# A change to a kernel

A Trainium2 kernel in raw Bass. Each change is traced through the code before it is run; then its result is given, and at the end why.

## The inputs

From the reference program:

~~~python
kernel_name = 'mk_perceiver_d1_seqx_r4_9c0083'
~~~

The reference program's inputs, by name, type and shape:

~~~text
x: float32 [2, 256, 256]
ctx_1024: float32 [2, 4096, 256]
L0_xattn_w_q: float32 [256, 1024]
L0_xattn_w_k: float32 [256, 1024]
L0_xattn_w_v: float32 [256, 1024]
L0_xattn_w_o: float32 [1024, 256]
L0_attn_Wq: float32 [256, 1024]
L0_attn_Wkv: float32 [256, 2048]
L0_attn_Wo: float32 [1024, 256]
L0_attn_pre_proj: float32 [16, 16]
L0_attn_post_proj: float32 [16, 16]
L0_attn_mem_k: float32 [16, 16, 64]
L0_attn_mem_v: float32 [16, 16, 64]
L0_ffn_w_gate: float32 [768, 256]
L0_ffn_w_up: float32 [768, 256]
L0_ffn_w_down: float32 [256, 768]
~~~

## The kernel

This version passes the check below. Parts that the changes do not touch are left out, as marked.

~~~python
from contextlib import ExitStack
import concourse.bass as bass
from concourse import mybir
F32 = mybir.dt.float32
F32R = mybir.dt.float32r
ALU = mybir.AluOpType
ACT = mybir.ActivationFunctionType
X = mybir.AxisListType.X
P = 128
BATCH, SEQ, D = 2, 256, 256
CTX = 4096
HEADS, DH = 16, 64
INNER = HEADS * DH
TOK_TILES = BATCH * SEQ // P
QT = SEQ // P
DC = D // P
PAIRS = HEADS // 2
SCALE = DH ** -0.5
# ... lines 19 to 22 left out
    def sbuf(self, name, shape, dtype=F32):
        return self.stack.enter_context(self.nc.sbuf_tensor(name, shape, dtype))
    def psum(self, name, shape, dtype=F32):
        return self.stack.enter_context(self.nc.psum_tensor(name, shape, dtype))
    def sem(self, name):
        return self.stack.enter_context(self.nc.semaphore(name))
def wait_past(eng, sem, value):
    if not isinstance(value, int) or value > 0:
        eng.wait_ge(sem, value)
NORMALISED = 3 * TOK_TILES
def normalise_rows(dve, x, out, stats, moments, chain, inverse_std):
    n = 0
    for t in range(TOK_TILES):
        dve.bn_stats(stats[:, t, :], x[:, t, :]).then_inc(chain, 1)
    n += TOK_TILES
    dve.wait_ge(chain, n)
    for t in range(TOK_TILES):
        dve.bn_aggr(moments[:, t, :], stats[:, t, :]).then_inc(chain, 1)
    n += TOK_TILES
    dve.wait_ge(inverse_std, 3)
    for t in range(TOK_TILES):
        dve.tensor_scalar(out[:, t, :], x[:, t, :], moments[:, t, 0:1], moments[:, t, 1:2],
                          ALU.subtract, ALU.mult).then_inc(chain, 1)
    assert n + TOK_TILES == NORMALISED
def invert_std(pool, moments, power, chain, inverse_std):
    pool.memset(power[:, :], -0.5).then_inc(inverse_std, 1)
    pool.wait_ge(chain, 2 * TOK_TILES)
    pool.tensor_scalar(moments[:, :, 1], moments[:, :, 1], EPS, None, ALU.add).then_inc(inverse_std, 1)
    pool.wait_ge(inverse_std, 2)
    pool.tensor_tensor(moments[:, :, 1], moments[:, :, 1], power[:, :], ALU.pow).then_inc(inverse_std, 1)
def cross_attention(nc, x, ctx_in, w_q, w_k, w_v, w_o, x_res, ident):
    CHUNK = 512
    STEPS = CTX // CHUNK
    KT = CHUNK // P
    LOAD = 4
    LOADS = CTX // P // LOAD
# ... lines 59 to 64 stand in the diff
        ctx_rows = r.sbuf("ctx_rows", [P, LOAD, D])
        ctxT_hi = r.sbuf("ctxT_hi", [P, DC, CTX], F32R)
        ctxT_lo = r.sbuf("ctxT_lo", [P, DC, CTX], F32R)
        k_split = r.sbuf("k_split", [P, 2, CTX], F32R)
# ... lines 69 to 105 stand in the diff
        norm_chain = r.sem("norm_chain")
        inverse_std = r.sem("inverse_std")
        xT_made = r.sem("xT_made")
        xT_copied = r.sem("xT_copied")
        ctxT_made = r.sem("ctxT_made")
        ctx_high = r.sem("ctx_high")
# ... lines 112 to 126 stand in the diff
        max_done = r.sem("max_done")
        max_chain = r.sem("max_chain")
        maxT_made = r.sem("maxT_made")
        max_ready = r.sem("max_ready")
        scores_made = r.sem("scores_made")
        exp_done = r.sem("exp_done")
        sum_done = r.sem("sum_done")
        fold_done = r.sem("fold_done")
        pv_done = r.sem("pv_done")
        den_made = r.sem("den_made")
        recip_done = r.sem("recip_done")
# ... lines 138 to 152 stand in the diff
        def rows_of(n):
            slot = slot_of(n)[0]
            return ctx_rows[:, :, :] if slot == 0 else more_rows[slot - 1]
        def load_before(n):
# ... lines 157 to 167 stand in the diff
            act.wait_ge(ctxT_made, n + 1)
            for c, bank in enumerate(context_banks(n)):
                act.activation(ctxT_hi[:, c, n % LOADS * CHUNK:(n % LOADS + 1) * CHUNK], bank, ACT.Copy
                               ).then_inc(ctx_high, 1)
        def context_low(dve, n):
            keys = slice(n % LOADS * CHUNK, (n % LOADS + 1) * CHUNK)
            for c, bank in enumerate(context_banks(n)):
                dve.wait_ge(ctx_high, DC * n + c + 1)
# ... lines 176 to 215 stand in the diff
            pool.memset(neg_max[:, :, :], 0.0).then_inc(consts_ready, 1)
            pool.memset(ones[:, :], 1.0).then_inc(consts_ready, 1)
            pool.wait_ge(consts_ready, 2)
            pool.memset(k_ones[DH:P, A, :].bitcast(F32), 0.0).then_inc(consts_ready, 1)
            pool.wait_ge(consts_ready, 3)
            invert_std(pool, moments, power, norm_chain, inverse_std)
            pool.wait_ge(inverse_std, 3)
# ... lines 223 to 241 stand in the diff
        def _(act):
# ... lines 243 to 320 stand in the diff
                dve.wait_ge(recip_done, before + 1)
                wait_past(dve, y_made, before)
                dve.tensor_tensor(outT[:, :], out_ps[:, SEQ:2 * SEQ], recip, ALU.mult).then_inc(outT_ready, 1)
            def add_output(before, b):
                dve.wait_ge(y_made, before + 1)
                dst = x_res[:, b * QT:(b + 1) * QT, :]
# ... lines 327 to 403 stand in the diff
                    for c in range(DC):
                        last = pe.transpose(context_banks(n)[c][:, t * P:(t + 1) * P],
                                            rows_of(n)[:, t, c * P:(c + 1) * P], ident[:, :])
                last.then_inc(ctxT_made, 1)
            def transpose_x():
                pe.wait_ge(norm_chain, NORMALISED)
                for c in range(DC):
                    for t in range(TOK_TILES):
# ... lines 412 to 487 stand in the diff
                pe.wait_ge(outT_ready, it + 1)
                pe.wait_ge(wo_loaded, 16 * (it + 1))
                for qt in range(QT):
                    last = mm(out_ps[:, qt * D:(qt + 1) * D], outT[:, qt * P:(qt + 1) * P], wo_pair[:, :],
# ... lines 492 to 550 stand in the diff
MEM = 16
KEYS = MEM + SEQ
ROWS = P // HEADS
GPS = 2
STEP_ROWS = GPS * ROWS
SA_STEPS = SEQ // STEP_ROWS
RING = 3
LOW = -3.0e38
FF = 768
FC = FF // P
BLOCK = 32
NB = FF * D // P // BLOCK
W_MAX = 2.0 ** 3 - 1.0
ROUND = 1.5 * 2.0 ** 23
TINY = 1e-12
WT_BANKS = FF * D // P // 512
GATE, UP, DOWN = range(3)
W_OPS = 9
W_PARTS = 6
def load_ffn_weight(sp, dst, w, loaded):
    sp.dma_start(dst.rearrange("p (t i) -> p t i", t=w.shape[0] // P),
                 w.rearrange("(t p) i -> p t i", p=P)).then_inc(loaded, 16)
def quantise_weight(dve, part, w, scales, chain, done):
    blocks = [P, NB, BLOCK]
    w = w.rearrange("p (b k) -> p b k", k=BLOCK)
    top, bottom, scale, inverse = (scales[:, n, :] for n in range(4))
    if part == 0:
        dve.tensor_reduce(top, w, X, ALU.max).then_inc(chain, 1)
    elif part == 1:
        dve.tensor_reduce(bottom, w, X, ALU.min).then_inc(chain, 1)
    elif part == 2:
# ... lines 582 to 584 left out
        dve.tensor_scalar(scale, top, 1.0 / W_MAX, TINY, ALU.mult, ALU.max).then_inc(chain, 1)
        dve.wait_ge(chain, done + 4)
        dve.reciprocal(inverse, scale).then_inc(chain, 1)
    elif part == 3:
        dve.wait_ge(chain, done + 5)
        dve.tensor_tensor(w, w, inverse.unsqueeze(2).to_broadcast(blocks), ALU.mult).then_inc(chain, 1)
    elif part == 4:
        dve.wait_ge(chain, done + 6)
        dve.tensor_scalar(w, w, ROUND, ROUND, ALU.add, ALU.subtract).then_inc(chain, 1)
        dve.wait_ge(chain, done + 7)
        dve.tensor_scalar(w, w, W_MAX, -W_MAX - 1.0, ALU.min, ALU.max).then_inc(chain, 1)
    else:
        dve.wait_ge(chain, done + 8)
        dve.tensor_tensor(w, w, scale.unsqueeze(2).to_broadcast(blocks), ALU.mult).then_inc(chain, 1)
def transpose_weight(pe, w, row_tiles, k, out, ident):
    width = FF * D // P // row_tiles
    c, t = k // row_tiles, k % row_tiles
    return pe.transpose(out, w[:, t * width + c * P:t * width + (c + 1) * P], ident[:, :])
def self_attention(nc, w_q, w_kv, w_o, pre_proj, post_proj, mem_k, mem_v, w_gate, w_up, hidden_wT,
                   x_res, ident):
    with ExitStack() as stack:
        r = Resources(nc, stack)
        shared = r.sbuf("shared", [P, 3 * HEADS * P])
        wq_sb = shared[:, 0:DC * INNER].rearrange("p (c n) -> p c n", c=DC)
        wkv_sb = shared[:, DC * INNER:3 * DC * INNER].rearrange("p (c n) -> p c n", c=DC)
        mixed = [shared[:, 0:HEADS * SEQ].rearrange("p (k i) -> p k i", k=HEADS),
                 shared[:, HEADS * SEQ:].rearrange("p (k i) -> p k i", k=HEADS)]
# ... lines 612 to 617 left out
        xn = normed[:, 0:TOK_TILES * D].rearrange("p (t d) -> p t d", t=TOK_TILES)
        xnT = normed[:, TOK_TILES * D:].rearrange("p (c n) -> p c n", c=DC)
# ... lines 620 to 656 left out
        xT_made = r.sem("xT_made2")
        xT_copied = r.sem("xT_copied2")
# ... lines 659 to 673 left out
        exp_done = r.sem("exp_done2")
# ... lines 675 to 682 left out
        y_made = r.sem("y_made2")
        y_added = r.sem("y_added2")
# ... lines 685 to 687 left out
        NQK = 2 * PAIRS
# ... lines 689 to 709 left out
        def _(sp):
            sp.dma_start(wq_sb, w_q.rearrange("(c p) n -> p c n", p=P)).then_inc(wq_in, 16)
# ... lines 712 to 721 left out
            for b in range(BATCH):
                for t in range(QT):
                    if b > 0:
                        sp.wait_ge(mix_made, (b - 1) * SA_STEPS + (t + 1) * SA_STEPS // QT)
                    for h in range(HEADS):
                        n = (b * QT + t) * PAIRS + h // 2
                        sp.wait_ge(dots_copied[n % 2], n // 2 + 1)
                        keys = dot_keys(t)
# ... lines 730 to 755 left out
        def copy_projection(copy, n):
            kind, m = projections[n]
            src = projection_bank(n)
# ... lines 759 to 769 left out
        def copy_dots(eng, scaled_copy, n):
            t = n // PAIRS % QT
            pair = n % PAIRS
            keys = dot_keys(t)
# ... lines 774 to 784 left out
        def _(act):
# ... lines 786 to 793 left out
            def exponentials(n):
                keys = step_keys(n % SA_STEPS)
# ... lines 796 to 832 left out
        def _(dve):
# ... lines 834 to 870 left out
            def maximum(n):
                keys = step_keys(n % SA_STEPS)
# ... lines 873 to 925 left out
        def _(pe):
            mm = pe.matmul
# ... lines 928 to 941 left out
            def project(n):
# ... lines 943 to 948 left out
                if n >= 4:
                    back = 4 if n < NQK else 2
# ... lines 951 to 1061 left out
def gated_ffn(nc, w_down, hidden_wT, x_res, out, ident):
    A_MAX = 2.0 ** 15 - 1.0
    U_STEPS = 65536.0
    N = BATCH * SEQ
    TOP, BOTH, SCL, INV = FC, FC + 1, FC + 2, FC + 3
    with ExitStack() as stack:
# ... lines 1068 to 1071 left out
        xn = r.sbuf("xn3", [P, TOK_TILES, D])
# ... lines 1073 to 1106 left out
        y_made = r.sem("y_made3")
        y_added = r.sem("y_added3")
        stored = r.sem("stored")
        INPUT, GATES, UPS, GATED, PRODUCT = range(5)
        CHUNKS = [TOK_TILES * D // 512, FC, FC, FC, FC]
        BEFORE = [sum(CHUNKS[:n]) for n in range(6)]
        PIECES = [1, 3, 0, 3, TOK_TILES]
        PASSES = 3
# ... lines 1115 to 1346 left out
def kernel(**inputs):
# ... lines 1348 to 1353 left out
    for name in _INS:
        a = _np.ascontiguousarray(inputs[name])
        arrays[f"in_{name}_dram"] = a
        args.append(nc.dram_tensor(f"in_{name}_dram", a.shape, _mybir.dt.from_np(a.dtype), kind="ExternalInput").ap())
    for i, (shape, dtype) in enumerate(_OUTS):
        dt = _mybir.dt.from_np(_np.dtype(dtype))
        args.append(nc.dram_tensor(f"out_{i}_dram", shape, dt, kind="ExternalOutput").ap())
# ... lines 1361 to 1364 left out
~~~

## The check

Each version is built for the chip and then run in the instruction-level simulator with its race detector on. The run must end, and the outputs must be finite and agree with the reference within bounds. A version can fail by a data race, a semaphore race, a deadlock, NaN or inf, wrong values, a read of memory that it has not written, or a refusal by the build. The simulator fills memory that was never written with NaN and refuses most reads of bytes that still belong to an earlier tile.

## Change 1, to the kernel above

~~~diff
--- before.py
+++ after.py
@@ -59,6 +59,10 @@
     HALF = CTX // P // 2
     PAIR = 2 * DH
     V_TILES = HALF // STEPS
+    UNITS = 2 * STEPS
+    SUMS = UNITS - 1
+    RING_P = 4
+    LOOPED = 4
     A, B = 0, 1
     with ExitStack() as stack:
         r = Resources(nc, stack)
@@ -69,37 +73,38 @@
         k_ones = r.sbuf("k_ones", [P, 2, CTX], F32R)
         v_near = r.sbuf("v_near", [P, HALF, PAIR])
         v_far = r.sbuf("v_far", [P, 2, HALF, PAIR])
-        q_twice = r.sbuf("q_twice", [P, 2, SEQ], F32R)
-        q_low_max = r.sbuf("q_low_max", [P, 2, SEQ], F32R)
-        probs = r.sbuf("probs", [P, 2, 2, KT * SEQ])
-        more_rows = [probs[:, n, h, :].rearrange("p (t d) -> p t d", t=LOAD) for n in range(2) for h in range(2)]
-        prob_sum = r.sbuf("prob_sum", [P, 2, KT * SEQ])
-        xn = prob_sum[:, 0, :].rearrange("p (t d) -> p t d", t=TOK_TILES)
+        q_twice = r.sbuf("q_twice", [P, 2, 2, SEQ], F32R)
+        q_low_max = r.sbuf("q_low_max", [P, 2, 2, SEQ], F32R)
+        probs = r.sbuf("probs", [P, RING_P, 2, 2 * SEQ])
+        more_rows = [probs[:, n, :, :].rearrange("p a (t d) -> p (a t) d", d=D) for n in range(RING_P)]
+        k_staged_rows = [probs[:, n, 0, :] for n in range(2)]
+        prob_sum = r.sbuf("prob_sum", [P, 2, 2 * SEQ])
+        xn = prob_sum[:, :, :].rearrange("p a (t d) -> p (a t) d", d=D)
+        recip = prob_sum[:, 0, SEQ:2 * SEQ]
         xnT = r.sbuf("xnT", [P, DC, BATCH * SEQ])
         stats = r.sbuf("stats", [P, TOK_TILES, 6])
         moments = r.sbuf("moments", [P, TOK_TILES, 2])
         power = r.sbuf("power", [P, TOK_TILES])
-        w_raw = r.sbuf("w_raw", [P, DC, 4 * PAIR])
+        wkv_raw = r.sbuf("wkv_raw", [P, DC, 3 * PAIR])
         w_hi = r.sbuf("w_hi", [P, DC, 3 * PAIR], F32R)
         w_lo = r.sbuf("w_lo", [P, DC, 3 * PAIR], F32R)
-        wq_pair = r.sbuf("wq_pair", [P, DC, 2 * DH])
+        wq_pair = r.sbuf("wq_pair", [P, DC, PAIR])
         wo_pair = r.sbuf("wo_pair", [P, D])
         step_max = r.sbuf("step_max", [P, QT, 2, STEPS])
         row_max = r.sbuf("row_max", [P, QT, 2])
         neg_max = r.sbuf("neg_max", [P, QT, P])
-        k_staged_b = [prob_sum[DH:P, B, n * CHUNK:(n + 1) * CHUNK] for n in range(2)]
-        recip = prob_sum[:, A, 2 * SEQ:3 * SEQ]
         outT = r.sbuf("outT", [P, SEQ])
         ones = r.sbuf("ones", [P, DH])
         scores = [r.psum("scores_a", [P, 2, CHUNK]), r.psum("scores_b", [P, 2, CHUNK])]
         k_ps = [r.psum("k_ps0", [P, CHUNK]), r.psum("k_ps1", [P, CHUNK])]
         v_ps = r.psum("v_ps", [P, CHUNK])
         out_ps = r.psum("out_ps", [P, CHUNK])
-        flat_scores = [s[:, :, :].rearrange("p a b -> p (a b)") for s in scores]
+        q_ps = k_ps[1][:, 0:SEQ]
         x_loaded = r.sem("x_loaded")
         SLOTS = 1 + len(more_rows)
         ctx_loaded = [r.sem(f"ctx_loaded{slot}") for slot in range(SLOTS)]
-        w_loaded = r.sem("w_loaded")
+        wkv_loaded = r.sem("wkv_loaded")
+        wq_loaded = r.sem("wq_loaded")
         wo_loaded = r.sem("wo_loaded")
         ones_a = r.sem("ones_a")
         consts_ready = r.sem("consts_ready")
@@ -112,15 +117,14 @@
         ctx_low = r.sem("ctx_low")
         w_high = r.sem("w_high")
         w_low = r.sem("w_low")
-        wq_copied = r.sem("wq_copied")
         q_made = r.sem("q_made")
         q_high = r.sem("q_high")
         q_low = r.sem("q_low")
         k_made = r.sem("k_made")
         k_high = r.sem("k_high")
         k_staged = r.sem("k_staged")
-        k_low = [r.sem("k_low_a"), r.sem("k_low_b")]
-        k_copied = r.sem("k_copied")
+        k_low = r.sem("k_low")
+        k_copied = [r.sem(f"k_copied{j}") for j in range(STEPS)]
         v_made = r.sem("v_made")
         v_copied = r.sem("v_copied")
         pre_made = r.sem("pre_made")
@@ -138,15 +142,29 @@
         outT_ready = r.sem("outT_ready")
         y_made = r.sem("y_made")
         y_added = r.sem("y_added")
+        def is_first(n):
+            return isinstance(n, int) and n == 0
+        def is_last(i):
+            return isinstance(i, int) and i == PAIRS - 1
+        def next_pair(b, i):
+            if not is_last(i):
+                return b, i + 1
+            return (b + 1, 0) if b < BATCH - 1 else None
         def v_before(b, i):
             return b * (PAIRS + 1) * STEPS + (0 if is_first(i) else (i + 1) * STEPS)
-        def v_pieces(b, i, parity, j):
-            for_next = not (isinstance(i, int) and i == PAIRS - 1)
+        def v_pieces(i, parity, j):
             if is_first(i):
-                return [(2 * j, parity, for_next), (2 * j + 1, 1 - parity, False)]
-            return [(j, parity, for_next)]
-        def v_bank(m):
-            return (out_ps, v_ps)[m % 2]
+                return [(2 * j, parity, True), (2 * j + 1, 1 - parity, False)]
+            return [(j, parity, not is_last(i))]
+        def v_order(i, parity):
+            spots = {}
+            for j in range(STEPS):
+                at = min(j + 2, STEPS)
+                pieces = v_pieces(i, parity, j)
+                for n, (m, half, for_next) in enumerate(pieces):
+                    before = len(pieces) > 1 and n == 0
+                    spots.setdefault((at, before), []).append((j, m, half, for_next))
+            return spots
         def slot_of(n):
             slots = [m % SLOTS if m < LOADS else 0 for m in range(n + 1)]
             return slots[n], slots[:n].count(slots[n])
@@ -157,11 +175,12 @@
             return max(m for m in range(n) if slot_of(m)[0] == slot_of(n)[0])
         def pairs_of_batch(eng, b, body):
             body(b * PAIRS, b, 0, 0)
-            with eng.Fori(0, PAIRS // 2 - 1) as k:
+            with eng.Fori(0, LOOPED // 2) as k:
                 for parity in (1, 0):
                     i = k * 2 + (2 - parity)
                     body(b * PAIRS + i, b, i, parity)
-            body((b + 1) * PAIRS - 1, b, PAIRS - 1, 1)
+            for i in range(LOOPED + 1, PAIRS):
+                body(b * PAIRS + i, b, i, i % 2)
         def context_banks(n):
             return [k_ps[c][:, :] if n >= LOADS else scores[n % 2][:, c, :] for c in range(DC)]
         def context_high(act, n):
@@ -176,40 +195,55 @@
                 dve.tensor_tensor(ctxT_lo[:, c, keys], bank, ctxT_hi[:, c, keys].bitcast(F32), ALU.subtract
                                   ).then_inc(ctx_low, 1)
         def next_group(b, i, j):
-            last_pair = isinstance(i, int) and i == PAIRS - 1 and b < BATCH - 1
-            return (b + 1) * LOADS + j - 1 if last_pair and j > 0 else None
-        def is_first(it):
-            return isinstance(it, int) and it == 0
+            return (b + 1) * LOADS + j - 1 if is_last(i) and b < BATCH - 1 and j > 0 else None
         def last_batch(b, i):
             return b - 1 if is_first(i) else b
+        def chunk(j):
+            return slice(j * CHUNK, (j + 1) * CHUNK)
         x_tiles = x.rearrange("b (t p) d -> p (b t) d", p=P)
         ctx_tiles = ctx_in.rearrange("b (p t) d -> b p t d", p=P)
         block = stack.enter_context(nc.Block())
         @block.sync
         def _(sp):
-            def load_weights(i):
-                widths = (PAIR, PAIR, PAIR if isinstance(i, int) and i == PAIRS - 1 else 2 * PAIR)
-                for n, (w, width) in enumerate(zip((w_q, w_k, w_v), widths)):
-                    sp.dma_start(w_raw[:, :, n * PAIR:n * PAIR + width],
+            def load_kv(i):
+                for at, w, width in ((0, w_k, PAIR), (PAIR, w_v, PAIR if is_last(i) else 2 * PAIR)):
+                    sp.dma_start(wkv_raw[:, :, at:at + width],
                                  w[:, bass.ds(i * PAIR, width)].rearrange("(c p) n -> p c n", p=P)
-                                 ).then_inc(w_loaded, 16)
+                                 ).then_inc(wkv_loaded, 16)
+            def load_q(i):
+                sp.dma_start(wq_pair[:, :, :], w_q[:, bass.ds(i * PAIR, PAIR)].rearrange("(c p) n -> p c n", p=P)
+                             ).then_inc(wq_loaded, 16)
+            def load_context(n):
+                slot, before = slot_of(n)
+                if before > 0:
+                    sp.wait_ge(ctxT_made, load_before(n) + 1)
+                tiles = slice(n % LOADS * LOAD, (n % LOADS + 1) * LOAD)
+                sp.dma_start(rows_of(n), ctx_tiles[n // LOADS, :, tiles, :]).then_inc(ctx_loaded[slot], 16)
+            def body(it, b, i, parity):
+                following = next_pair(b, i)
+                for j in range(STEPS):
+                    sp.wait_ge(k_high, 2 * (STEPS * it + j) + 2)
+                    for h, half in ((A, slice(0, DH)), (B, slice(DH, P))):
+                        sp.dma_start(k_ones[half, h, chunk(j)].bitcast(F32), k_split[half, h, chunk(j)].bitcast(F32)
+                                     ).then_inc(k_copied[j], 16)
+                    if j == 0 and following is not None:
+                        sp.wait_ge(w_low, it + 1)
+                        load_kv(following[1])
+                        sp.wait_ge(q_made, it + 1)
+                        load_q(following[1])
+                    if j == 4:
+                        wait_past(sp, y_made, it)
+                        sp.dma_start(wo_pair[:, :], w_o[bass.ds(i * P, P), :]).then_inc(wo_loaded, 16)
             sp.dma_start(x_res[:, :, :], x_tiles).then_inc(x_loaded, 16)
+            for n in range(LOADS):
+                load_context(n)
+                if n == SLOTS - 1:
+                    load_kv(0)
+                    load_q(0)
             for b in range(BATCH):
-                for n in range(b * LOADS, (b + 1) * LOADS):
-                    slot, before = slot_of(n)
-                    if before > 0:
-                        sp.wait_ge(ctxT_made, load_before(n) + 1)
-                    tiles = slice(n % LOADS * LOAD, (n % LOADS + 1) * LOAD)
-                    sp.dma_start(rows_of(n), ctx_tiles[b, :, tiles, :]).then_inc(ctx_loaded[slot], 16)
-                    if n == SLOTS - 1:
-                        load_weights(0)
-                def body(it, b, i, parity):
-                    wait_past(sp, w_low, it)
-                    wait_past(sp, wq_copied, it)
-                    if not is_first(it):
-                        load_weights(i)
-                    wait_past(sp, y_made, it)
-                    sp.dma_start(wo_pair[:, :], w_o[bass.ds(i * P, P), :]).then_inc(wo_loaded, 16)
+                if b > 0:
+                    for n in range(b * LOADS, (b + 1) * LOADS):
+                        load_context(n)
                 pairs_of_batch(sp, b, body)
         @block.gpsimd
         def _(pool):
@@ -223,19 +257,23 @@
             pool.memset(k_ones[0:DH, B, :].bitcast(F32), 0.0).then_inc(consts_ready, 1)
             pool.wait_ge(consts_ready, 4)
             pool.memset(k_ones[0:1, B, :].bitcast(F32), 1.0).then_inc(consts_ready, 1)
+            def low_weights(it):
+                pool.wait_ge(w_high, it + 1)
+                pool.tensor_tensor(w_lo[:, :, :], wkv_raw[:, :, :], w_hi[:, :, :].bitcast(F32), ALU.subtract
+                                   ).then_inc(w_low, 1)
             def body(it, b, i, parity):
-                pool.wait_ge(w_high, it + 1)
-                pool.tensor_tensor(w_lo[:, :, :], w_raw[:, :, PAIR:], w_hi[:, :, :].bitcast(F32),
-                                   ALU.subtract).then_inc(w_low, 1)
-                pool.wait_ge(w_low, it + 1)
                 for j in range(STEPS):
-                    keys = slice(j * CHUNK, (j + 1) * CHUNK)
                     pool.wait_ge(k_staged, STEPS * it + j + 1)
                     pool.wait_ge(k_high, 2 * (STEPS * it + j) + 2)
-                    pool.tensor_tensor(k_split[0:DH, B, keys], k_staged_b[j % 2], k_split[DH:P, B, keys].bitcast(F32),
-                                       ALU.subtract).then_inc(k_low[B], 1)
-                pool.wait_ge(k_low[B], STEPS * (it + 1))
+                    staged = k_staged_rows[j % 2]
+                    pool.tensor_tensor(k_split[DH:P, A, chunk(j)], staged[0:DH],
+                                       k_split[0:DH, A, chunk(j)].bitcast(F32), ALU.subtract).then_inc(k_low, 1)
+                    pool.tensor_tensor(k_split[0:DH, B, chunk(j)], staged[DH:P],
+                                       k_split[DH:P, B, chunk(j)].bitcast(F32), ALU.subtract).then_inc(k_low, 1)
+                if next_pair(b, i) is not None:
+                    low_weights(it + 1)
             pool.wait_ge(consts_ready, 5)
+            low_weights(0)
             for b in range(BATCH):
                 pairs_of_batch(pool, b, body)
         @block.scalar
@@ -243,78 +281,84 @@
             act.wait_ge(consts_ready, 3)
             act.activation(k_ones[DH:DH + 1, A, :], ones[DH:DH + 1, 0:1].to_broadcast([1, CTX]), ACT.Copy
                            ).then_inc(ones_a, 1)
-            def split_weights(it, b, i):
-                act.wait_ge(w_loaded, 48 * it + 48)
-                wait_past(act, v_made, v_before(b, i))
-                act.activation(w_hi[:, :, :], w_raw[:, :, PAIR:], ACT.Copy).then_inc(w_high, 1)
-                act.activation(wq_pair[:, :, :], w_raw[:, :, 0:PAIR], ACT.Copy).then_inc(wq_copied, 1)
-            def copy_v(b, i, parity, j):
-                for m, half, for_next in v_pieces(b, i, parity, j):
-                    act.wait_ge(v_made, v_before(b, i) + m + 1)
-                    src = v_bank(m)[:, :].rearrange("p (t d) -> p t d", t=V_TILES)
-                    tiles = slice(j * V_TILES, (j + 1) * V_TILES)
-                    if for_next:
-                        act.activation(v_far[:, parity, tiles, :], src[:, :, PAIR:2 * PAIR], ACT.Copy)
-                    own = v_near[:, tiles, :] if half == parity else v_far[:, half, tiles, :]
-                    act.activation(own, src[:, :, 0:PAIR], ACT.Copy).then_inc(v_copied, 1)
-            def body(it, b, i, parity):
-                if not is_first(it):
-                    split_weights(it, b, i)
+            def high_weights(it, v_pieces_before):
+                act.wait_ge(wkv_loaded, 32 * it + 32)
+                wait_past(act, v_made, v_pieces_before)
+                act.activation(w_hi[:, :, :], wkv_raw[:, :, :], ACT.Copy).then_inc(w_high, 1)
+            def high_queries(it, parity):
                 act.wait_ge(q_made, it + 1)
                 for h in (A, B):
                     for half in (0, DH):
-                        act.activation(q_twice[half:half + DH, h, :], v_ps[h * DH:(h + 1) * DH, 0:SEQ],
+                        act.activation(q_twice[half:half + DH, parity, h, :], q_ps[h * DH:(h + 1) * DH],
                                        ACT.Copy).then_inc(q_high, 1)
+            def copy_keys(it, j):
+                act.wait_ge(k_made, STEPS * it + j + 1)
+                ps = k_ps[j % 2]
+                act.activation(k_split[0:DH, A, chunk(j)], ps[0:DH, :], ACT.Copy).then_inc(k_high, 1)
+                act.activation(k_split[DH:P, B, chunk(j)], ps[DH:P, :], ACT.Copy).then_inc(k_high, 1)
+                if j >= 2:
+                    act.wait_ge(k_low, 2 * (STEPS * it + j - 1))
+                elif not is_first(it):
+                    act.wait_ge(sum_done, SUMS * it - 3 + j)
+                    act.wait_ge(pv_done, STEPS * it - 1)
+                act.activation(k_staged_rows[j % 2], ps[:, :], ACT.Copy).then_inc(k_staged, 1)
+            def copy_v(b, i, parity, j, m, half, for_next):
+                act.wait_ge(v_made, v_before(b, i) + m + 1)
+                src = v_ps[:, :].rearrange("p (t d) -> p t d", t=V_TILES)
+                tiles = slice(j * V_TILES, (j + 1) * V_TILES)
+                if for_next:
+                    act.activation(v_far[:, parity, tiles, :], src[:, :, PAIR:2 * PAIR], ACT.Copy)
+                own = v_near[:, tiles, :] if half == parity else v_far[:, half, tiles, :]
+                act.activation(own, src[:, :, 0:PAIR], ACT.Copy).then_inc(v_copied, 1)
+            def body(it, b, i, parity):
+                following = next_pair(b, i)
+                spots = v_order(i, parity)
                 for j in range(STEPS + 1):
-                    if j < STEPS:
-                        keys = slice(j * CHUNK, (j + 1) * CHUNK)
-                        act.wait_ge(k_made, STEPS * it + j + 1)
-                        ps = k_ps[j % 2]
-                        act.activation(k_split[0:DH, A, keys], ps[0:DH, :], ACT.Copy).then_inc(k_high, 1)
-                        act.activation(k_split[DH:P, B, keys], ps[DH:P, :], ACT.Copy).then_inc(k_high, 1)
-                        if j >= 2:
-                            act.wait_ge(k_low[B], STEPS * it + j - 1)
-                        act.activation(k_staged_b[j % 2], ps[DH:P, :], ACT.Copy).then_inc(k_staged, 1)
-                    if j > 0:
-                        keys = slice((j - 1) * CHUNK, j * CHUNK)
-                        act.wait_ge(k_high, 2 * (STEPS * it + j))
-                        act.activation(k_ones[0:DH, A, keys], k_split[0:DH, A, keys].bitcast(F32), ACT.Copy
-                                       ).then_inc(k_copied, 1)
-                        act.activation(k_ones[DH:P, B, keys], k_split[DH:P, B, keys].bitcast(F32), ACT.Copy
-                                       ).then_inc(k_copied, 1)
-                    if j > 3:
-                        copy_v(b, i, parity, j - 4)
-                copy_v(b, i, parity, STEPS - 3)
-                copy_v(b, i, parity, STEPS - 2)
+                    if is_first(i) if j == 0 else j < STEPS:
+                        copy_keys(it, j)
+                    for before in (True, False):
+                        for piece in spots.get((j, before), []):
+                            copy_v(b, i, parity, *piece)
+                last_piece = spots[STEPS, False][-1]
                 act.wait_ge(maxT_made, it + 1)
-                act.activation(q_low_max[DH:P, A, :], k_ps[0][DH:P, 0:SEQ], ACT.Copy).then_inc(max_ready, 1)
-                for j in range(STEPS):
-                    for h in (A, B):
-                        n = 2 * (STEPS * it + j) + h
-                        act.wait_ge(scores_made, n + 1)
-                        if j >= 2 or not is_first(it):
-                            act.wait_ge(sum_done, n - 3)
-                            act.wait_ge(pv_done, STEPS * it + j - 1)
-                        act.activation(probs[:, j % 2, h, :], flat_scores[h], ACT.Exp, scale=SCALE
-                                       ).then_inc(exp_done, 1)
-                    if j == 0:
-                        copy_v(b, i, parity, STEPS - 1)
-                    if next_group(b, i, j) is not None:
-                        context_high(act, next_group(b, i, j))
+                act.activation(q_low_max[DH:P, parity, A, :], k_ps[0][DH:P, 0:SEQ], ACT.Copy).then_inc(max_ready, 1)
+                for u in range(UNITS):
+                    act.wait_ge(scores_made, UNITS * it + u + 1)
+                    if u < 2:
+                        act.wait_ge(k_low, 2 * (STEPS * it + STEPS - 2 + u) + 2)
+                    if u >= RING_P or not is_first(it):
+                        back = u - RING_P
+                        act.wait_ge(sum_done, SUMS * it + (max(back, 1) if back >= 0 else back + 1))
+                        act.wait_ge(pv_done, STEPS * it + back // 2 + 1)
+                    act.activation(probs[:, u % RING_P, :, :], scores[u % 2][:, :, :], ACT.Exp, scale=SCALE
+                                   ).then_inc(exp_done, 1)
+                    if u == 1 and following is not None:
+                        high_queries(it + 1, 1 - parity)
+                    if u == 3 and following is not None:
+                        high_weights(it + 1, v_before(*following))
+                    if u % 2 == 1 and next_group(b, i, u // 2) is not None:
+                        context_high(act, next_group(b, i, u // 2))
                 if next_group(b, i, STEPS) is not None:
                     context_high(act, next_group(b, i, STEPS))
+                if not is_last(i):
+                    copy_keys(it + 1, 0)
+            for n in range(LOADS):
+                context_high(act, n)
+                if n == LOADS - 3:
+                    high_weights(0, 0)
+            high_queries(0, 0)
+            act.wait_ge(consts_ready, 5)
             for b in range(BATCH):
-                if b == 0:
-                    for n in range(LOADS):
-                        context_high(act, n)
-                        if n == LOADS - 3:
-                            split_weights(0, 0, 0)
-                    act.wait_ge(consts_ready, 5)
                 pairs_of_batch(act, b, body)
         @block.vector
         def _(dve):
             dve.wait_ge(x_loaded, 16)
             normalise_rows(dve, x_res, xn, stats, moments, norm_chain, inverse_std)
+            def low_queries(it, parity):
+                dve.wait_ge(q_high, 4 * it + 4)
+                for h, half in ((A, slice(0, DH)), (B, slice(DH, P))):
+                    dve.tensor_tensor(q_low_max[half, parity, h, :], q_ps[half], q_twice[half, parity, h, :].bitcast(F32),
+                                      ALU.subtract).then_inc(q_low, 1)
             def divide(before):
                 dve.wait_ge(den_made, before + 1)
                 dve.reciprocal(recip, out_ps[:, 0:SEQ]).then_inc(recip_done, 1)
@@ -327,77 +371,60 @@
                 dve.tensor_tensor(dst, dst, out_ps[:, :].rearrange("p (t d) -> p t d", t=QT), ALU.add
                                   ).then_inc(y_added, 1)
             def body(it, b, i, parity):
-                def low_queries():
-                    dve.wait_ge(q_high, 4 * it + 4)
-                    dve.tensor_tensor(q_low_max[0:DH, A, :], v_ps[0:DH, 0:SEQ], q_twice[0:DH, A, :].bitcast(F32),
-                                      ALU.subtract).then_inc(q_low, 1)
-                    dve.tensor_tensor(q_low_max[DH:P, B, :], v_ps[DH:P, 0:SEQ], q_twice[DH:P, B, :].bitcast(F32),
-                                      ALU.subtract).then_inc(q_low, 1)
                 if not is_first(it):
                     divide(it - 1)
-                for j in range(STEPS + 1):
-                    if j < STEPS:
-                        keys = slice(j * CHUNK, (j + 1) * CHUNK)
-                        n = STEPS * it + j
-                        ps = k_ps[j % 2]
-                        dve.wait_ge(k_high, 2 * n + 1)
-                        dve.tensor_tensor(k_split[DH:P, A, keys], ps[0:DH, :], k_split[0:DH, A, keys].bitcast(F32),
-                                          ALU.subtract).then_inc(k_low[A], 1)
+                for j in range(STEPS):
+                    for qt in range(QT):
+                        dve.wait_ge(pre_made, QT * (STEPS * it + j) + qt + 1)
+                        dve.tensor_reduce(step_max[:, qt, :, j], scores[qt][:, :, :], X, ALU.max).then_inc(max_done, 1)
                     if j == 1 and not is_first(it):
                         add_output(it - 1, last_batch(b, i))
-                    if j > 0:
-                        for h in (A, B):
-                            dve.wait_ge(pre_made, 2 * (STEPS * it + j - 1) + h + 1)
-                            dve.tensor_reduce(step_max[:, :, 1 - h, j - 1], scores[h][:, :, :], X, ALU.max
-                                              ).then_inc(max_done, 1)
-                    if j == 2:
-                        low_queries()
-                dve.wait_ge(max_done, 2 * STEPS * (it + 1))
+                dve.wait_ge(max_done, QT * STEPS * (it + 1))
                 dve.tensor_reduce(row_max[:, :, :], step_max[:, :, :, :], X, ALU.max).then_inc(max_chain, 1)
                 dve.wait_ge(max_chain, 2 * it + 1)
                 dve.tensor_scalar(neg_max[:, :, 0:P:DH], row_max[:, :, :], -1.0, None, ALU.mult
                                   ).then_inc(max_chain, 1)
                 dve.wait_ge(maxT_made, it + 1)
-                dve.tensor_copy(q_low_max[0:DH, B, :], k_ps[0][0:DH, 0:SEQ]).then_inc(max_ready, 1)
-                for j in range(STEPS):
-                    for h in (A, B):
-                        n = 2 * (STEPS * it + j) + h
-                        dve.wait_ge(exp_done, n + 1)
-                        if j == 0:
-                            dve.tensor_copy(prob_sum[:, h, :], probs[:, 0, h, :]).then_inc(sum_done, 1)
-                        else:
-                            dve.wait_ge(sum_done, n - 1)
-                            dve.tensor_tensor(prob_sum[:, h, :], prob_sum[:, h, :], probs[:, j % 2, h, :], ALU.add
-                                              ).then_inc(sum_done, 1)
-                    if next_group(b, i, j) is not None:
-                        context_low(dve, next_group(b, i, j))
-                dve.wait_ge(sum_done, 2 * STEPS * (it + 1))
-                half = KT * SEQ // 2
-                dve.tensor_tensor(prob_sum[:, :, 0:half], prob_sum[:, :, 0:half], prob_sum[:, :, half:2 * half],
-                                  ALU.add).then_inc(fold_done, 1)
-                dve.wait_ge(fold_done, 2 * it + 1)
+                dve.tensor_copy(q_low_max[0:DH, parity, B, :], k_ps[0][0:DH, 0:SEQ]).then_inc(max_ready, 1)
+                for u in range(1, UNITS):
+                    dve.wait_ge(exp_done, UNITS * it + u + 1)
+                    if u == 1:
+                        dve.tensor_tensor(prob_sum[:, :, :], probs[:, 0, :, :], probs[:, 1, :, :], ALU.add
+                                          ).then_inc(sum_done, 1)
+                    else:
+                        dve.wait_ge(sum_done, SUMS * it + u - 1)
+                        dve.tensor_tensor(prob_sum[:, :, :], prob_sum[:, :, :], probs[:, u % RING_P, :, :], ALU.add
+                                          ).then_inc(sum_done, 1)
+                    if u == 1 and next_pair(b, i) is not None:
+                        low_queries(it + 1, 1 - parity)
+                    if u % 2 == 1 and next_group(b, i, u // 2) is not None:
+                        context_low(dve, next_group(b, i, u // 2))
+                dve.wait_ge(sum_done, SUMS * (it + 1))
                 dve.tensor_tensor(prob_sum[:, :, 0:SEQ], prob_sum[:, :, 0:SEQ], prob_sum[:, :, SEQ:2 * SEQ],
                                   ALU.add).then_inc(fold_done, 1)
                 if next_group(b, i, STEPS) is not None:
                     context_low(dve, next_group(b, i, STEPS))
+            for n in range(LOADS):
+                context_low(dve, n)
+                if n == 3:
+                    for c in range(DC):
+                        dve.wait_ge(xT_made, c + 1)
+                        dve.tensor_copy(xnT[:, c, :], k_ps[c][:, :]).then_inc(xT_copied, 1)
+            low_queries(0, 0)
             for b in range(BATCH):
-                for n in range(LOADS if b == 0 else 0):
-                    context_low(dve, n)
-                    if n == 3:
-                        for c in range(DC):
-                            dve.wait_ge(xT_made, c + 1)
-                            dve.tensor_copy(xnT[:, c, :], k_ps[c][:, :]).then_inc(xT_copied, 1)
                 pairs_of_batch(dve, b, body)
             divide(BATCH * PAIRS - 1)
             add_output(BATCH * PAIRS - 1, BATCH - 1)
         @block.tensor
         def _(pe):
             mm = pe.matmul
+            PASSES = [(w, s, c) for w, s in ((w_hi, ctxT_lo), (w_lo, ctxT_hi), (w_hi, ctxT_hi)) for c in range(DC)]
             def transpose_context(n):
                 slot, before = slot_of(n)
                 pe.wait_ge(ctx_loaded[slot], 16 * (before + 1))
                 if n >= LOADS:
                     pe.wait_ge(ctx_low, DC * n)
+                    pe.wait_ge(q_low, 2 * (n // LOADS) * PAIRS + 2)
                 elif n >= 2:
                     pe.wait_ge(ctx_low, DC * (n - 1))
                 for t in range(LOAD):
@@ -412,76 +439,75 @@
                         last = pe.transpose(k_ps[c][:, t * P:(t + 1) * P], xn[:, t, c * P:(c + 1) * P], ident[:, :])
                     last.then_inc(xT_made, 1)
             def project_q(it, b):
-                pe.wait_ge(wq_copied, it + 1)
+                pe.wait_ge(wq_loaded, 16 * it + 16)
+                wait_past(pe, k_staged, STEPS * it)
                 for c in range(DC):
-                    last = mm(v_ps[:, 0:SEQ], wq_pair[:, c, :], xnT[:, c, b * SEQ:(b + 1) * SEQ],
+                    last = mm(q_ps, wq_pair[:, c, :], xnT[:, c, b * SEQ:(b + 1) * SEQ],
                               start=(c == 0), stop=(c == DC - 1))
                 last.then_inc(q_made, 1)
-            def passes_of():
-                return [(w, s, c) for w, s in ((w_hi, ctxT_lo), (w_lo, ctxT_hi), (w_hi, ctxT_hi)) for c in range(DC)]
             def project_k(it, j):
-                passes = passes_of()
-                for n, (w, s, c) in enumerate(passes):
-                    last = mm(k_ps[j % 2][:, :], w[:, c, 0:PAIR], s[:, c, j * CHUNK:(j + 1) * CHUNK],
-                              start=(n == 0), stop=(n == len(passes) - 1))
+                if j == 0:
+                    pe.wait_ge(w_low, it + 1)
+                elif j == 1:
+                    pe.wait_ge(q_low, 2 * it + 2)
+                else:
+                    pe.wait_ge(k_staged, STEPS * it + j - 1)
+                for n, (w, s, c) in enumerate(PASSES):
+                    last = mm(k_ps[j % 2][:, :], w[:, c, 0:PAIR], s[:, c, chunk(j)],
+                              start=(n == 0), stop=(n == len(PASSES) - 1))
                 last.then_inc(k_made, 1)
-            def project_v(it, b, i, parity, j, tiles=None):
-                passes = passes_of()
-                pieces = v_pieces(b, i, parity, j)
-                todo = [(piece, t) for piece in pieces for t in range(V_TILES)]
-                if tiles is not None:
-                    todo = todo[len(todo) // 2:] if tiles else todo[:len(todo) // 2]
-                for (m, half, for_next), t in todo:
-                    if t == 0 and m == 0:
-                        wait_past(pe, y_added, it)
-                    elif t == 0 and m == 1:
-                        pe.wait_ge(q_low, 2 * it + 2)
-                    elif t == 0:
-                        pe.wait_ge(v_copied, v_before(b, i) + m - 1)
-                    width = 2 * PAIR if for_next else PAIR
+            def project_v(b, i, j, m, half, for_next):
+                before = v_before(b, i) + m
+                wait_past(pe, v_copied, before)
+                width = 2 * PAIR if for_next else PAIR
+                for t in range(V_TILES):
                     tile = half * HALF + j * V_TILES + t
-                    for n, (w, s, c) in enumerate(passes):
-                        last = mm(v_bank(m)[:, t * 2 * PAIR:t * 2 * PAIR + width], s[:, c, tile * P:(tile + 1) * P],
-                                  w[:, c, PAIR:PAIR + width], start=(n == 0), stop=(n == len(passes) - 1))
-                    if t == V_TILES - 1:
-                        last.then_inc(v_made, 1)
-            def scores_for_max(it, j):
-                keys = slice(j * CHUNK, (j + 1) * CHUNK)
-                for h in (A, B):
-                    pe.wait_ge(k_low[h], STEPS * it + j + 1)
+                    for n, (w, s, c) in enumerate(PASSES):
+                        last = mm(v_ps[:, t * 2 * PAIR:t * 2 * PAIR + width], s[:, c, tile * P:(tile + 1) * P],
+                                  w[:, c, PAIR:PAIR + width], start=(n == 0), stop=(n == len(PASSES) - 1))
+                last.then_inc(v_made, 1)
+            def scores_for_max(it, parity, j):
+                pe.wait_ge(k_high, 2 * (STEPS * it + j) + 2)
+                for qt in range(QT):
                     if j > 0:
-                        pe.wait_ge(max_done, 2 * (STEPS * it + j - 1) + h + 1)
+                        pe.wait_ge(max_done, QT * (STEPS * it + j - 1) + qt + 1)
                     else:
-                        wait_past(pe, exp_done, 2 * STEPS * it)
-                    for qt in range(QT):
-                        last = mm(scores[h][:, qt, :], q_twice[:, h, qt * P:(qt + 1) * P], k_split[:, h, keys],
-                                  start=True, stop=True)
+                        wait_past(pe, exp_done, UNITS * it - 1 + qt)
+                    for h, half in ((A, slice(0, DH)), (B, slice(DH, P))):
+                        last = mm(scores[qt][:, 1 - h, :], q_twice[half, parity, h, qt * P:(qt + 1) * P],
+                                  k_split[half, h, chunk(j)], start=True, stop=True)
                     last.then_inc(pre_made, 1)
-            def scores_by_keys(it, j, h):
-                if j > 0:
-                    pe.wait_ge(exp_done, 2 * (STEPS * it + j - 1) + h + 1)
-                for t in range(KT):
-                    keys = slice((j * KT + t) * P, (j * KT + t + 1) * P)
-                    out = flat_scores[h][:, t * SEQ:(t + 1) * SEQ]
-                    mm(out, k_split[:, h, keys], q_twice[:, h, :], start=True, stop=False)
-                    last = mm(out, k_ones[:, h, keys], q_low_max[:, h, :], start=False, stop=True)
-                last.then_inc(scores_made, 1)
+            def scores_by_keys(it, parity, j):
+                pe.wait_ge(k_low, 2 * (STEPS * it + j) + 2)
+                pe.wait_ge(k_copied[j], 32 * it + 32)
+                for p in range(2):
+                    if j > 0:
+                        pe.wait_ge(exp_done, UNITS * it + 2 * (j - 1) + p + 1)
+                    for h in (A, B):
+                        for t in range(2):
+                            at = (j * KT + 2 * p + t) * P
+                            out = scores[p][:, 1 - h, t * SEQ:(t + 1) * SEQ]
+                            mm(out, k_split[:, h, at:at + P], q_twice[:, parity, h, :], start=True, stop=False)
+                            last = mm(out, k_ones[:, h, at:at + P], q_low_max[:, parity, h, :], start=False, stop=True)
+                    last.then_inc(scores_made, 1)
             def product_with_v(it, b, i, parity, j):
                 if j == 0:
-                    pe.wait_ge(v_copied, v_before(b, i) + len(v_pieces(b, i, parity, 0)) * STEPS)
-                pe.wait_ge(exp_done, 2 * (STEPS * it + j) + 2)
+                    pe.wait_ge(v_copied, v_before(b, i) + len(v_pieces(i, parity, 0)) * STEPS)
+                    wait_past(pe, y_added, it)
+                pe.wait_ge(exp_done, UNITS * it + 2 * j + 2)
                 for t in range(KT):
                     half, tile = (j * KT + t) // HALF, (j * KT + t) % HALF
                     v = v_near[:, tile, :] if half == parity else v_far[:, 1 - parity, tile, :]
+                    unit = (2 * j + t // 2) % RING_P
                     for h in (A, B):
                         last = mm(out_ps[h * DH:(h + 1) * DH, SEQ:2 * SEQ], v[:, h * DH:(h + 1) * DH],
-                                  probs[:, j % 2, h, t * SEQ:(t + 1) * SEQ],
+                                  probs[:, unit, 1 - h, t % 2 * SEQ:(t % 2 + 1) * SEQ],
                                   start=(j == 0 and t == 0), stop=(j == STEPS - 1 and t == KT - 1))
                 last.then_inc(pv_done, 1)
             def sum_over_keys(it):
-                pe.wait_ge(fold_done, 2 * it + 2)
+                pe.wait_ge(fold_done, it + 1)
                 for h in (A, B):
-                    last = mm(out_ps[h * DH:(h + 1) * DH, 0:SEQ], ones[:, :], prob_sum[:, h, 0:SEQ],
+                    last = mm(out_ps[h * DH:(h + 1) * DH, 0:SEQ], ones[:, :], prob_sum[:, 1 - h, 0:SEQ],
                               start=True, stop=True)
                 last.then_inc(den_made, 1)
             def project_output(it):
@@ -492,59 +518,51 @@
                               start=True, stop=True)
                 last.then_inc(y_made, 1)
             def body(it, b, i, parity):
-                project_q(it, b)
-                if not is_first(it):
-                    sum_over_keys(it - 1)
-                pe.wait_ge(w_low, it + 1)
-                for j in range(STEPS):
-                    if j >= 2:
-                        pe.wait_ge(k_low[A], STEPS * it + j - 1)
-                        pe.wait_ge(k_staged, STEPS * it + j - 1)
-                    if is_first(i):
-                        pe.wait_ge(ctx_low, DC * (j + 1 if b == 0 else (b + 1) * LOADS))
-                    project_k(it, j)
+                following = next_pair(b, i)
+                spots = v_order(i, parity)
+                def make_v(j, before):
+                    for n, piece in enumerate(spots.get((j, before), [])):
+                        if n == 1 and following is not None:
+                            project_q(it + 1, following[0])
+                        project_v(b, i, *piece)
+                for j in range(STEPS + 1):
+                    if is_first(i) and j < STEPS:
+                        pe.wait_ge(ctx_low, DC * (b + 1) * LOADS)
+                    if is_first(i) if j == 0 else j < STEPS:
+                        project_k(it, j)
                     if j == 1 and not is_first(it):
+                        sum_over_keys(it - 1)
+                    make_v(j, True)
+                    if j > 0:
+                        scores_for_max(it, parity, j - 1)
+                    make_v(j, False)
+                    if j == 2 and not is_first(it):
                         project_output(it - 1)
-                    if j == 2 and is_first(i):
-                        pe.wait_ge(ctx_low, DC * (b + 1) * LOADS)
-                    if j > 1:
-                        scores_for_max(it, j - 2)
-                    if j > 3:
-                        project_v(it, b, i, parity, j - 4)
-                scores_for_max(it, STEPS - 2)
-                project_v(it, b, i, parity, STEPS - 4)
-                scores_for_max(it, STEPS - 1)
-                project_v(it, b, i, parity, STEPS - 3)
-                project_v(it, b, i, parity, STEPS - 2)
                 pe.wait_ge(max_chain, 2 * it + 2)
                 for qt in range(QT):
                     last = pe.transpose(k_ps[0][:, qt * P:(qt + 1) * P], neg_max[:, qt, :], ident[:, :])
                 last.then_inc(maxT_made, 1)
-                project_v(it, b, i, parity, STEPS - 1, tiles=0)
-                pe.wait_ge(q_low, 2 * it + 2)
                 pe.wait_ge(max_ready, 2 * it + 2)
-                pe.wait_ge(k_copied, 2 * STEPS * (it + 1))
                 for j in range(STEPS):
-                    for h in (A, B):
-                        scores_by_keys(it, j, h)
-                    if j == 0:
-                        project_v(it, b, i, parity, STEPS - 1, tiles=1)
+                    scores_by_keys(it, parity, j)
                     if j > 0:
                         product_with_v(it, b, i, parity, j - 1)
                     if next_group(b, i, j) is not None:
                         transpose_context(next_group(b, i, j))
+                if not is_last(i):
+                    project_k(it + 1, 0)
                 product_with_v(it, b, i, parity, STEPS - 1)
                 if next_group(b, i, STEPS) is not None:
                     transpose_context(next_group(b, i, STEPS))
+            for n in range(LOADS):
+                transpose_context(n)
+                if n == 2:
+                    transpose_x()
+            pe.wait_ge(xT_copied, DC)
+            pe.wait_ge(consts_ready, 5)
+            pe.wait_ge(ones_a, 1)
+            project_q(0, 0)
             for b in range(BATCH):
-                for n in range(LOADS if b == 0 else 0):
-                    transpose_context(n)
-                    if n == 2:
-                        transpose_x()
-                if b == 0:
-                    pe.wait_ge(xT_copied, DC)
-                    pe.wait_ge(consts_ready, 5)
-                    pe.wait_ge(ones_a, 1)
                 pairs_of_batch(pe, b, body)
             sum_over_keys(BATCH * PAIRS - 1)
             project_output(BATCH * PAIRS - 1)
~~~

### Trace

1. The diff in order.
- Constants: UNITS=16, SUMS=15, RING_P=4, LOOPED=4.
- Buffers: `q_twice`, `q_low_max` gain a parity slot. `probs` becomes [P,4,2,512]; `more_rows`, `k_staged_rows`, `xn`, `recip` are views. `w_raw` splits into `wkv_raw` and a directly loaded `wq_pair`. `q_ps` lies in `k_ps[1]`.
- Semaphores: `wkv_loaded`, `wq_loaded`, one `k_low`, eight `k_copied[j]`.
- Helpers: `next_pair`, `v_pieces`, `v_order`, a new loop split.
- SP: per-chunk copies k_split to k_ones, early weight loads.
- Pool: both low halves of the keys, low weights one pair ahead.
- ACT: `copy_keys`, `copy_v` placed by `v_order`, exponentials by unit.
- DVE: maxima per query tile, a sum ring, early `low_queries`.
- PE: `project_q` one pair ahead, `v_ps` as the only V bank, `make_v`, reordered scores.

2. Space. `probs` stays at 16 KiB, `prob_sum` falls from 8 to 4 KiB, the two query buffers grow by 2 KiB each, and `w_raw` falls from 4 to 3 KiB. The net change is -1 KiB. `probs[:, n, :, :]` regrouped with d=256 gives [P,4,256], as `ctx_rows` has. PSUM tensors are the same eight banks.

3. Prologue. Do staged keys overwrite context rows still being read? `k_staged_rows[0]` is `probs[:, 0, 0, :]`, which also holds context rows. ACT runs `context_high` for n=0..7 first, each behind `ctxT_made >= n+1`, so all eight transposes are complete before `copy_keys(0, 0)`. The overlap closes there. `xT_copied >= 2` precedes `project_q(0, 0)`, so `k_ps[1]` is free for `q_ps`.

4. Queries. ACT writes all four (half, h) pieces of `q_twice` at parity 0. DVE waits `q_high >= 4` and writes `q_low_max` A on 0:64 and B on 64:128. PE's `project_k(0, 1)` waits `q_low >= 2` before it reuses `k_ps[1]`. No reader of `q_ps` remains then.

5. Weights. `load_kv(1)` follows `w_low >= 1`, and pool's increment follows `w_high >= 1`, so both readers of `wkv_raw` are done. `load_q(1)` follows `q_made >= 1`. `wkv_loaded` targets 32 and then 64; `wq_loaded` targets 16 and then 32. These are full totals of the two streams.

6. Key copies by DMA. Each chunk issues two increments of 16 on `k_copied[j]`, and PE waits for 32*it+32, so a partial count cannot pass. Can pair it+1 add to this count before PE has waited? Its first key copy on ACT comes after the sixteenth exponential, hence after `scores_made` for every unit, each of which follows PE's wait. That is ordered. The same chain protects `k_ones` and `k_split` from being overwritten early.

7. Maximum scores. The A matmul contracts partitions 0:64 and writes `scores[qt][:, 1, :]`; B contracts 64:128 and writes `scores[qt][:, 0, :]`. Each is a 512-word slice, a separate bank. The Trainium skill's PSUM page warns of different row tiles writing one bank × quadrant; here the banks differ. `step_max[:, qt, :, j]` keeps B at 0 and A at 1, agreeing with the rows 0 and 64 used after the transpose.

8. V order for the first pair, i=0, parity=0. `v_pieces` returns `[(2 * j, parity, True), (2 * j + 1, 1 - parity, False)]`. `v_order` uses `at = min(j + 2, STEPS)` and `before = len(pieces) > 1 and n == 0`.
- j=0: at=2, m=0 in (2, True), m=1 in (2, False).
- j=1: at=3, m=2 and m=3.
- j=5: at=7, m=10 in (7, True), m=11 in (7, False).
- j=6: at=8, m=12 in (8, True), m=13 in (8, False).
- j=7: at=min(9, 8)=8, m=14 in (8, True), m=15 in (8, False).
So the last spot is walked as 12, 14, then 13, 15. Does the single-bank handshake permit that?

9. The handshake. `project_v` has `before = v_before(b, i) + m` and `wait_past(pe, v_copied, before)`. With `v_before(0, 0)` = 0:
- m=0 waits for nothing, v_made becomes 1, ACT waits v_made>=1, v_copied becomes 1.
- m=1 waits v_copied>=1, and m=2 waits for 2. A middle one, m=7, waits for 7 after pieces 0..6. All pass.
- m=11 waits 11; v_copied becomes 12.
- At j=8, `make_v(8, True)`: m=12 waits v_copied>=12, passes, v_made=13. ACT's `copy_v` for m=12 waits v_made>=13 and raises v_copied to 13.
- The list's second entry has n=1, so `project_q(1, 0)` is issued: wq_loaded>=32 comes from SP, and k_staged>=8 is reached because ACT ran `copy_keys(0, 7)` at j=7.
- Then m=14 waits v_copied>=14. Only 13 pieces (0..12) exist, and v_copied is 13.

10. Can anything else raise `v_copied`? Its only increment is in `copy_v`. ACT's next instruction of that kind is m=14 as well, since it walks `spots.get((j, before), [])` in the same order, and it waits `v_made >= 0 + 14 + 1` = 15 while v_made is 13. The increment of v_made to 14 comes from the `project_v` that PE is blocked in. PE waits on ACT, and ACT on PE. Piece m=13 lies behind both on their queues.

11. Does something release it or fail earlier? The counts depend on program order alone, not on timing. Up to this point key projection j=2..7 waits for k_staged 1..6; ACT from j=2 waits for k_low 2..12, which pool supplies after both k_staged and k_high. DVE's `max_done` progress answers `scores_for_max` through j-1=6. Those run through. Past the block, `(8, False)` also has two entries and would issue `project_q(1, 0)` a second time, but it is never reached.

12. Weighing. Steps 3 to 7 close. The cycle in steps 8 to 10 is certain on every schedule, in the first pair of batch 0, before any output. The forecast is that PE stops at v_copied>=14 and ACT at v_made>=15: a deadlock.

Verdict before the run: it deadlocks (chance of passing: 3 in 100).

### Result

The version deadlocked.

~~~text
DeadlockException: Deadlock detected!
simulate(): machine quiescent with 43 timeline(s) still parked — deadlock:
  core 0 I-134: parked on SemWait { wait: SyncWait { sync_type: semaphore, id: 125, ant_name: Some("k_high"), wait_mode: sem_ge_reg, wait_value: None, wait_reg: Some("SP_tmp_131") }, receive_overhead_ns: 0 }
  core 0 I-1501: parked on SemWait { wait: SyncWait { sync_type: semaphore, id: 136, ant_name: Some("v_made"), wait_mode: sem_ge_imm, wait_value: Some(15), wait_reg: None }, receive_overhead_ns: 8 }
  core 0 I-3780: parked on SemWait { wait: SyncWait { sync_type: semaphore, id: 138, ant_name: Some("pre_made"), wait_mode: sem_ge_imm, wait_value: Some(15), wait_reg: None }, receive_overhead_ns: 7 }
[cut]
~~~

## Trying a fix

Steps 8 to 10 found this: the parked `v_made` wait for 15 is ACT's piece 14. Piece 13 must come between 12 and 14. Moving only piece 14 to `(STEPS, False)` restores that order for both engines and removes step 11's second `project_q`.

~~~diff
--- before.py
+++ after.py
@@ -163,5 +163,5 @@
                 pieces = v_pieces(i, parity, j)
                 for n, (m, half, for_next) in enumerate(pieces):
-                    before = len(pieces) > 1 and n == 0
+                    before = len(pieces) > 1 and n == 0 and j < STEPS - 1
                     spots.setdefault((at, before), []).append((j, m, half, for_next))
             return spots
~~~

Spot `(8, True)` holds 12 and `(8, False)` holds 13, 14, 15, so each `v_copied` target is one that ACT can reach. `project_q` runs once, after 13, with `k_staged` at 8. Later pairs keep their order and no space total changes. The ring counts 15*it and 16*it and the two query parities also recount correctly. The remaining risk is a race further on, in code that the deadlock kept from running. Chance of passing: 85 in 100.

The patched version passed the check.

The pass confirms that restoring piece order clears the cycle and that no race or wrong value lay behind it; the patched version was not run on a chip. The patch cures the fault and gives up no part of the change. "Later pairs keep their order" is too wide: the first pair of batch 1 also has i=0, so its order changes from 12, 14, 13, 15 to 12, 13, 14, 15 as well.

## Why change 1 failed

The rule comes from the code: a counting handshake whose target is `v_before(b, i) + m` needs the pieces issued in the order of m. Before the change `project_v` and `copy_v` were called with rising j, and each took its own list from `v_pieces`, so the pieces were always in order. A chip would hang too (not run): both waits stand in the instruction streams, and nothing else raises either semaphore.

The trace in hindsight. The forecast was right, and steps 8 to 10 decided it. The printed `pre_made` target of 15 also fits step 11, where maxima finish through j-1=6, giving 2*7 = 14. Step 11 named a second fault, the repeated `project_q(1, 0)` at (8, False). The patched version lacks it, since (8, True) then holds one piece and only (8, False) reaches n=1. The deadlock itself could not test the by-key scores, which were never reached; the pass of the patched version runs them and bears out steps 6 and 7.

To carry over. When a change groups pieces of work into schedule spots by a clamped index such as `min(j + 2, STEPS)`, list the clamped last spot by hand and check that every piece is issued in the order that its semaphore count assumes.
